# A change to a kernel

A Trainium2 kernel in raw Bass. Each change is traced through the code before it is run; then its result is given, and at the end why.

## The inputs

From the reference program:

~~~python
kernel_name = 'mk_seq_postln_d4_jaxref_r8_fc1d3a'
~~~

The reference program's inputs, by name, type and shape:

~~~text
L0_attn_x: float32 [4, 512, 128]
L0_attn_w_qkv: float32 [128, 384]
L0_attn_ln_w: float32 [128]
L0_attn_w_proj: float32 [128, 128]
L0_ffn_router_weight: float32 [16, 128]
L0_ffn_e_bias: float32 [16]
L0_ffn_gate_w: float32 [16, 64, 128]
L0_ffn_up_w: float32 [16, 64, 128]
L0_ffn_down_w: float32 [16, 128, 64]
L0_ffn_sh_gate_w: float32 [128, 128]
L0_ffn_sh_up_w: float32 [128, 128]
L0_ffn_sh_down_w: float32 [128, 128]
L1_attn_Wq: float32 [24, 128]
L1_attn_Wk: float32 [24, 128]
L1_attn_Wv: float32 [128, 128]
L1_attn_Wo: float32 [128, 128]
L1_attn_scale: float32 []
L1_ffn_w_g: float32 [128, 8]
L1_ffn_c_fc: float32 [8, 128, 512]
L1_ffn_c_proj: float32 [8, 512, 128]
L2_attn_w_aq: float32 [128, 8, 128]
L2_attn_w_ak: float32 [128, 8, 128]
L2_attn_w_av: float32 [128, 8, 128]
L2_attn_w_ao: float32 [8, 128, 128]
L2_ffn_positions: int32 [128]
L2_ffn_theta: float32 [32]
L2_ffn_gamma1: float32 [128]
L2_ffn_gamma2: float32 [128]
L2_ffn_q_w: float32 [128, 1024]
L2_ffn_q_b: float32 [1024]
L2_ffn_k_w: float32 [128, 1024]
L2_ffn_k_b: float32 [1024]
L2_ffn_v_w: float32 [128, 1024]
L2_ffn_v_b: float32 [1024]
L2_ffn_o_w: float32 [1024, 128]
L2_ffn_o_b: float32 [128]
L2_ffn_router_w: float32 [128, 31]
L2_ffn_router_b: float32 [31]
L2_ffn_sh_w1: float32 [128, 128]
L2_ffn_sh_b1: float32 [128]
L2_ffn_sh_w2: float32 [128, 128]
L2_ffn_sh_b2: float32 [128]
L2_ffn_re_w1: float32 [31, 128, 128]
L2_ffn_re_b1: float32 [31, 128]
L2_ffn_re_w2: float32 [31, 128, 128]
L2_ffn_re_b2: float32 [31, 128]
L3_attn_W_in: float32 [512, 128]
L3_attn_conv_w: float32 [256, 1, 4]
L3_attn_conv_b: float32 [256]
L3_attn_W_gates: float32 [512, 256]
L3_attn_b_gates: float32 [512]
L3_attn_forget_base: float32 [256]
L3_attn_W_out: float32 [128, 256]
L3_attn_gamma1: float32 [128]
L3_attn_gamma2: float32 [128]
L3_attn_W_grow: float32 [512, 128]
L3_attn_W_shrink: float32 [128, 256]
L3_ffn_task_ids: int32 [4]
L3_ffn_gw1: float32 [128, 256]
L3_ffn_gb1: float32 [256]
L3_ffn_gw2: float32 [256, 8]
L3_ffn_gb2: float32 [8]
L3_ffn_We1: float32 [8, 128, 256]
L3_ffn_be1: float32 [8, 256]
L3_ffn_We2: float32 [8, 256, 128]
L3_ffn_be2: float32 [8, 128]
L3_ffn_Ws1: float32 [128, 256]
L3_ffn_bs1: float32 [256]
L3_ffn_Ws2: float32 [256, 128]
L3_ffn_bs2: float32 [128]
~~~

## The kernel

This version passes the check below. Parts that the changes do not touch are left out, as marked.

~~~python
from contextlib import ExitStack
import numpy as np
import concourse.bass as bass
from concourse import mybir
F32 = mybir.dt.float32
BF16 = mybir.dt.bfloat16
U32 = mybir.dt.uint32
F32R = mybir.dt.float32r
ACT = mybir.ActivationFunctionType
ALU = mybir.AluOpType
AX = mybir.AxisListType
P = 128
B = 4
T = 512
N = B * T
NT = N // P
QT = T // P
NEG = -1.0e30
EXPERTS = 8
CAPACITY = int(2 * 1.25 * N / EXPERTS)
# ... lines 21 to 23 left out
def cols(c, n=T):
    return bass.ds(c * n, n)
class Stage:
    def __init__(self, core, name):
        self.core, self.nc, self.name = core, core.nc, name
# ... lines 29 to 36 left out
    def sb(self, name, shape, dtype=F32):
        return self.ctx.enter_context(self.nc.sbuf_tensor(f"{self.name}_{name}", shape, dtype))
    def sem(self, name):
        self.sems.append(self.nc.alloc_semaphore(f"{self.name}_{name}"))
        return self.sems[-1]
class Steps:
    def __init__(self, engine, sem, base=0):
        self.engine, self.sem, self.base, self.n = engine, sem, base, 0
# ... lines 45 to 49 left out
    def sync(self, sp):
        pass
    def tensor_early(self, pe):
        pass
    def tensor(self, pe, out_ready):
        pass
    def scalar(self, act):
        pass
    def vector(self, dve, b):
        pass
class Core:
    def __init__(self, nc, ctx, dram):
        self.nc, self.dram = nc, dram
        self.spent = []
        def sb(name, shape, dtype=F32):
            return ctx.enter_context(nc.sbuf_tensor(name, shape, dtype))
        self.x = sb("x_fm", [P, N])
        self.sum = sb("sum_fm", [P, N])
        self.psum = ctx.enter_context(nc.psum_tensor("psum", [P, 8, T], F32))
        self.ident = sb("ident", [P, P])
# ... lines 70 to 74 left out
        self.maskb = sb("maskb", [P, P], BF16)
# ... lines 76 to 79 left out
    core.spent = []
def keep_busy(core, pe, bank, n):
    for _ in range(n):
        core.nc.tensor.matmul(core.psum[:, bank, 0:T // 2], core.mean_w[:], core.rope_tables[:, 0, 0:T // 2], start=True, stop=True)
# ... lines 84 to 90 left out
    tables, scale = core.rope_tables, 64 ** -0.5
# ... lines 92 to 98 left out
        ident_loaded, angles_loaded, consts_loaded, tiles_ready, reduced, sin_ready, dve_step = (st.sem(n) for n in (
            "ident_loaded", "angles_loaded", "consts_loaded", "tiles_ready", "reduced", "sin_ready", "dve_step"))
# ... lines 101 to 118 left out
            def _(pe):
                pe.wait_ge(ident_loaded, 16)
                for b in range(B):
                    pe.wait_ge(x_loaded[b], 16)
                    for q in range(QT):
                        last = nc.tensor.transpose(core.psum[:, b, q * P:(q + 1) * P], xt[:, b * QT + q, :], core.ident[:])
                    last.then_inc(tiles_ready, 1)
            @block.scalar
            def _(act):
                for b in range(B):
                    act.wait_ge(tiles_ready, b + 1)
                    nc.scalar.activation(core.x[:, cols(b)], core.psum[:, b, :], ACT.Copy)
                act.wait_ge(reduced, 1)
                nc.scalar.activation(sin, ang[:], ACT.Sin).then_inc(sin_ready, 1)
                nc.scalar.activation(sin_h[:], ang[:], ACT.Sin, scale=0.5).then_inc(sin_ready, 1)
# ... lines 134 to 155 left out
        self.core, self.nc, self.src, self.dst, self.center, self.eps_col, self.gamma, self.src_ready = core, core.nc, src, dst, center, eps_col, gamma, src_ready
# ... lines 157 to 162 left out
    def wait(self, engine, b):
        engine.wait_ge(self.out_ready, b + 1)
# ... lines 165 to 177 left out
        to = self.sq[:, b % 2, :]
# ... lines 179 to 201 left out
    def __init__(self, core, first, second=None, ahead=None):
        self.core, self.first, self.second, self.ahead = core, first, second, ahead or Ahead()
        self.last = second or first
        self.wait = self.last.wait
    def sync(self, sp):
        self.ahead.sync(sp)
    def gpsimd(self, pool):
        if self.second is not None:
            for b in range(B):
                self.second.square(pool, self.core.nc.gpsimd, b)
# ... lines 212 to 259 left out
        head = Head(core, Norm(core, st, name, src, dst, center=True, eps_col=0), ahead=ahead)
        with core.nc.Block() as block:
            @block.sync
            def _(sp):
                head.sync(sp)
            @block.tensor
            def _(pe):
                head.tensor(pe)
            @block.scalar
            def _(act):
                head.scalar(act)
            @block.vector
            def _(dve):
                head.vector(dve)
class StoreFront(Ahead):
    def __init__(self, core, st):
        self.core = core
# ... lines 277 to 280 left out
        nc, core = self.core.nc, self.core
# ... lines 282 to 291 left out
    def vector(self, dve, b):
        if b >= 1:
            self.copy(dve, b - 1)
        if b == B - 1:
            self.copy(dve, b)
    def sync(self, sp):
        for b in range(B):
            sp.wait_ge(self.tiles_out, b + 1)
            sp.dma_start(self.out[:, b * QT:(b + 1) * QT, :], self.xt[:, b * QT:(b + 1) * QT, :]).then_inc(self.stored, 16)
        sp.wait_ge(self.stored, 16 * B)
# ... lines 302 to 312 left out
    def sync(self, sp):
        sp.dma_start(self.wqkv[:], self.dram["l0_wqkv"]).then_inc(self.loaded, 16)
        sp.dma_start(self.wmask[:], self.dram["c_wmask"]).then_inc(self.loaded, 16)
        sp.dma_start(self.vecs[:, 0:1], self.dram["l0_lnw"]).then_inc(self.loaded, 16)
        sp.dma_start(self.vecs[:, 1:5], self.dram["c_headmask"]).then_inc(self.loaded, 16)
        sp.dma_start(self.wproj[:], self.dram["l0_wproj"]).then_inc(self.loaded, 16)
def window_attention(core):
    nc, dram = core.nc, core.dram
    G, HG, W = 4, 4, 4
    L = 32
# ... lines 323 to 337 left out
        p_t = st.sb("p_t", [P, G, QT * HG * L])
# ... lines 339 to 499 left out
                def transpose(c, g):
                    dve.wait_ge(p_ready, G * c + g + 1)
                    nc.vector.transpose(p_t[:, g, :], p_sb[:, g, :]).then_inc(pt_ready, 1)
# ... lines 503 to 539 left out
SENT = -3.0e38
HIT = 3.0e38
PLACES = 4
# ... lines 543 to 546 left out
        self.core, self.x, self.resid = core, x, resid
        self.act_func, self.n_slots, self.ring, self.tiles, self.glu = act_func, n_slots, ring, tiles, glu
# ... lines 549 to 556 left out
        self.w_hi, self.w_lo = (st.sb(f"w_{n}", [P, ring, w_cols], F32R) for n in ("hi", "lo"))
        self.x_hi, self.x_lo = (st.sb(f"x_{n}", [P, N], F32R) for n in ("hi", "lo"))
        self.acc = [core.psum[:, 4 + b, :] for b in range(B)]
        self.w_loaded = [st.sem(f"w{r}_loaded") for r in range(ring)]
        self.x_rounded, self.w_rounded, self.w_split = (st.sem(n) for n in ("x_rounded", "w_rounded", "w_split"))
# ... lines 562 to 571 left out
    def round_x(self, act, head):
        for b in range(B):
            head.wait(act, b)
            self.core.nc.scalar.activation(self.x_hi[:, cols(b)], self.x[:, cols(b)], ACT.Copy).then_inc(self.x_rounded, 1)
# ... lines 576 to 587 left out
    up, tiles, ring, glu, n_slots = ex.up, ex.tiles, ex.ring, ex.glu, ex.n_slots
# ... lines 589 to 597 left out
        hi, lo = (st.sb(n, [P, PLACES, T], F32R) for n in ("hi", "lo"))
# ... lines 599 to 727 left out
                    return {} if ex.b1 is None else {"bias": ex.b1[:, s * tiles + t:s * tiles + t + 1]}
# ... lines 729 to 807 left out
        self.core, self.ex, self.x, self.n_experts = core, ex, x, n_experts
        self.KT = 2 if hid_dram is not None else 1
        self.rw = st.sb("rw", [P, self.KT, n_experts])
        self.bias = st.sb("bias", [P, n_experts])
# ... lines 812 to 825 left out
    def sync(self, sp):
        for to, of in self.loads:
            sp.dma_start(to, of).then_inc(self.loaded, 16)
        for s in range(self.ex.ring):
            self.ex.load_weights(sp, s)
    def tensor(self, pe, out_ready):
        if self.hw is None:
            pe.wait_ge(self.loaded, 16 * len(self.loads))
            for b in range(B):
                pe.wait_ge(out_ready, b + 1)
                for t in range(b * QT, (b + 1) * QT):
                    last = self.core.nc.tensor.matmul(self.logits[:, t, :], self.x[:, t * P:(t + 1) * P], self.rw[:, 0, :], start=True, stop=True)
            last.then_inc(self.logits_ready, 1)
# ... lines 839 to 841 left out
    rw, bias, logits, loaded, logits_ready, loads = front.rw, front.bias, front.logits, front.loaded, front.logits_ready, front.loads
# ... lines 843 to 845 left out
        scores = st.sb("scores", [P, NT, E])
# ... lines 847 to 849 left out
        mask = st.sb("mask", [P, NT, E])
# ... lines 851 to 870 left out
            def _(sp):
                head.sync(sp)
            @block.gpsimd
            def _(pool):
                for s in range(ex.ring):
                    ex.split_weights(pool, s)
                ex.split_x(pool)
# ... lines 878 to 1032 left out
    return Norm(core, st, name, core.sum, core.x, center=True, eps_col=0, **places)
# ... lines 1034 to 1039 left out
        front = RouterFront(core, st, ex, x=core.x, w_dram=d["l0_router"], n_experts=16, bias_dram=d["l0_ebias"], table=([P, 2, 16], d["c_tri"]))
        head = Head(core, layer_norm(core, st, "n0a"), ahead=front)
# ... lines 1042 to 1045 left out
        self.core = core
# ... lines 1047 to 1051 left out
        self.w1_hi, self.w1_lo = (st.sb(f"w1_{n}", [P, EXPERTS, T], F32R) for n in ("hi", "lo"))
# ... lines 1053 to 1060 left out
        for to, name in ((self.rw, "l1_router"), (self.counts, "c_counts"), (self.slot_base, "c_slotbase"), (self.home, "c_home")):
# ... lines 1062 to 1072 left out
    def tensor(self, pe, out_ready):
        pe.wait_ge(self.consts_loaded, 4 * 16)
        for b in range(B):
            pe.wait_ge(out_ready, b + 1)
            for t in range(b * QT, (b + 1) * QT):
                last = self.core.nc.tensor.matmul(self.logits[:, t, :], self.core.x[:, t * P:(t + 1) * P], self.rw[:], start=True, stop=True)
        last.then_inc(self.logits_ready, 1)
def capacity_router(core, front, head, rows, slots, chosen):
    nc = core.nc
    E = EXPERTS
# ... lines 1083 to 1094 left out
            def _(sp):
                head.sync(sp)
            @block.gpsimd
            def _(pool):
                pool.wait_ge(front.consts_loaded, 4 * 16)
                nc.gpsimd.tensor_copy(rows[:, :, :, P:P + 1].bitcast(U32), front.home[:].unsqueeze(3))
                for b in range(B):
                    pool.wait_ge(first_rows, b + 1)
                    tiles = slice(b * QT, (b + 1) * QT)
                    nc.gpsimd.tensor_copy(rows[:, tiles, 1, 0:P], rows[:, tiles, 0, 0:P])
# ... lines 1105 to 1167 left out
def capacity_experts(core, front, rows, slots, chosen, w1_hi, w1_lo):
    nc, dram = core.nc, core.dram
    E = EXPERTS
    J = CAPACITY // P
    HALF = 3
# ... lines 1173 to 1178 left out
        x_hi, x_lo = (st.sb(f"x_{n}", [P, 2, CAPACITY], F32R) for n in ("hi", "lo"))
# ... lines 1180 to 1183 left out
        (sent_first, sent, turned, x_rounded, x_split, hid_psum, hid_ready, out_psum, out_ready, returned, joined) = (st.sem(n) for n in (
            "sent_first", "sent", "turned", "x_rounded", "x_split", "hid_psum", "hid_ready", "out_psum", "out_ready", "returned", "joined"))
        (all_rounded, all_split, shares_ready, weight_ready, weight_psum, weight_copied, all_hid_psum, all_hid_ready, all_out_psum, weighed, added) = (
            st.sem(n) for n in ("all_rounded", "all_split", "shares_ready", "weight_ready", "weight_psum", "weight_copied", "all_hid_psum",
                                "all_hid_ready", "all_out_psum", "weighed", "added"))
# ... lines 1189 to 1324 left out
                def round_x(i):
                    for c in range(2):
                        act.wait_ge(turned, 2 * i + c + 1)
                        nc.scalar.activation(x_hi[:, i % 2, bass.ds(firsts[c], widths[c])], x_bank[c], ACT.Copy).then_inc(x_rounded, 1)
# ... lines 1329 to 1420 left out
        front = RouterFront(core, st, ex, x=core.x, w_dram=d["l3_router"], n_experts=8, bias_dram=d["l3_rbias"], hid_dram=d["l3_gw1"],
                            hid_bias_dram=d["l3_gb1"], more_loads=[(b1[:], d["l3_b1"]), (b2[:], d["l3_b2"])])
        head = Head(core, layer_norm(core, st, "n3a"), ahead=front)
        router(core, "r3", "softmax_top", front, head, top=2, gates_t=gt, ex=ex)
        experts(core, "e3", ex)
def rope_attention(core, name, front, head, *, x, heads):
    nc = core.nc
    G = 8
    NU = B * G
    RING = 5
    AHEAD = 2
    biased = front.v_bias is not None
    w, w_loaded, tables, tables_loaded, v_bias, o_bias = front.w, front.w_loaded, front.tables, front.tables_loaded, front.v_bias, front.o_bias
    merged = heads == 1
    dv = P // heads
    half = dv // 2
    halves = [(lo, lo + half if lo // half % 2 == 0 else lo - half) for lo in range(0, P, half)]
    order = (3, 0, 2, 1)
    per_unit = QT * heads
    n_items = NU * per_unit
    steps = NU * QT
    qk_cols = P + 1 if biased else P
    v_at, o_at = 2 * qk_cols, 2 * qk_cols + P
    copy_on_dve = [(j % 2 == 0 if heads == 2 else order[j % QT] in (3, 0)) for j in range(n_items)]
# ... lines 1445 to 1448 left out
    with Stage(core, name) as st:
        raw, swapped, rot = (st.sb(n, [P, 2, T]) for n in ("raw", "swapped", "rot"))
        qs, ks = (st.sb(n, [P, 3, T]) for n in "qk")
        vs = st.sb("v", [P, 4, QT, P])
        wvo = st.sb("wvo", [P, G, P]) if merged else None
        w_hi, w_lo = (st.sb(f"w_{n}", [P, G, 2, P], F32R) for n in ("hi", "lo"))
        x_hi, x_lo = (st.sb(f"x_{n}", [P, N], F32R) for n in ("hi", "lo"))
        w_rounded, w_split, x_rounded, x_split = (st.sem(n) for n in ("w_rounded", "w_split", "x_rounded", "x_split"))
# ... lines 1457 to 1465 left out
        cos_ready = [st.sem(f"{n}_cos_ready") for n in "qk"]
# ... lines 1467 to 1471 left out
        mask_zeroed, mask_set = st.sem("mask_zeroed"), st.sem("mask_set")
        ring = [core.psum[:, k, :] for k in range(RING)]
        misc = [core.psum[:, RING + k, :] for k in range(2)]
# ... lines 1475 to 1477 left out
        with nc.Block() as block:
# ... lines 1479 to 1518 left out
            def _(pe):
                def project_q(V):
# ... lines 1521 to 1534 left out
                def project_k(V):
# ... lines 1536 to 1550 left out
                def prepare():
# ... lines 1552 to 1562 left out
                def scores(K):
# ... lines 1564 to 1575 left out
                def transpose(K, h):
                    j, q = K * heads + h, order[K % QT]
                    pe.wait_ge(probs_ready, j + 1)
                    for k in range(q + 1):
                        last = nc.tensor.transpose(ring[j % RING][:, k * P:(k + 1) * P], probs[:, j % 4, k * P:(k + 1) * P], core.ident[:])
                    last.then_inc(pt_psum, 1)
                def values(U, key_tiles):
# ... lines 1583 to 1592 left out
                    for k in key_tiles:
                        for h in range(heads):
                            d = slice(h * dv, (h + 1) * dv)
                            stationary = vs[:, b, k, :] if merged else vs[:, U % 4, k, d]
                            last = nc.tensor.matmul(misc[1][d, k * P:T], stationary, p_t[:, U % 2, h, k, k * P:T], start=k == 0, stop=k == QT - 1,
                                                    skip_group_check=True)
# ... lines 1599 to 1617 left out
                def between(U, slot):
# ... lines 1619 to 1662 left out
            def _(act):
                def unrotated(V, j):
# ... lines 1665 to 1669 left out
                    at = (j + 1) * qk_cols - 1
                    bias = {"bias": w[:, g, at:at + 1]} if biased else {}
                    nc.scalar.activation(raw[:, j, :], misc[j], ACT.Identity, **bias).then_inc(raw_ready[j], 1)
                def exponential(K):
# ... lines 1674 to 1676 left out
                    for j, h in step_items(K):
# ... lines 1678 to 1680 left out
                        nc.scalar.activation(probs[:, j % 4, 0:(q + 1) * P], ring[j % RING][:, 0:(q + 1) * P], ACT.Exp, scale=-1.0,
                                             bias=nmax[:, j % 8:j % 8 + 1], accum_out=rsum[:, U % 2, q, h:h + 1]).then_inc(probs_ready, 1)
                def copy_t(K):
# ... lines 1684 to 1696 left out
                def round_w(g):
                    act.wait_ge(w_loaded[g], 16)
                    pair = w[:, g, 0:2 * qk_cols].rearrange("p (j n) -> p j n", j=2)[:, :, 0:P]
                    nc.scalar.activation(w_hi[:, g, :, :], pair, ACT.Copy).then_inc(w_rounded, 1)
                def round_x(b):
                    head.wait(act, b)
                    nc.scalar.activation(x_hi[:, cols(b)], x[:, cols(b)], ACT.Copy).then_inc(x_rounded, 1)
# ... lines 1704 to 1727 left out
            def _(dve):
                def cosine(V, j):
                    dve.wait_ge(raw_ready[j], V + 1)
                    if V >= 1:
                        dve.wait_ge(qk_ready, 2 * V - 1 + j)
                    nc.vector.tensor_tensor(rot[:, j, :], raw[:, j, :], tables[:, 2 * j, :], ALU.mult).then_inc(cos_ready[j], 1)
                def copy_v(V):
# ... lines 1735 to 1738 left out
                    bias = v_bias[:, g * P:(g + 1) * P].unsqueeze(1).to_broadcast([P, QT, P])
                    nc.vector.tensor_tensor(vs[:, V % 4, :, :], misc[0].rearrange("p (t d) -> p t d", d=P), bias, ALU.add).then_inc(v_ready, 1)
                def prepare():
                    for k, to in enumerate([vs[:, b, :, :].rearrange("p t d -> p (t d)") for b in range(B)]
                                           + [wvo[:, 4 * k:4 * k + 4, :].rearrange("p g d -> p (g d)") for k in range(2)]):
                        dve.wait_ge(prep_psum, k + 1)
                        nc.vector.tensor_copy(to, (ring + [acc])[k]).then_inc(prep_done, 1)
                def maximum(K, which=slice(None)):
                    q = order[K % QT]
                    for j, h in step_items(K)[which]:
# ... lines 1749 to 1752 left out
                        nc.vector.tensor_tensor_reduce(s, s, mask[:, (QT - 1 - q) * P:], scale=-1.0, scalar=-SENT, op0=ALU.add, op1=ALU.min,
                                                       accum_out=nmax[:, j % 8:j % 8 + 1]).then_inc(max_ready, 1)
                def copy_t(K):
                    U, q = K // QT, order[K % QT]
                    for j, h in step_items(K):
                        if copy_on_dve[j]:
# ... lines 1759 to 1761 left out
                            nc.vector.tensor_copy(p_t[:, U % 2, h, 0:q + 1, q * P:(q + 1) * P],
                                                  ring[j % RING][:, 0:(q + 1) * P].rearrange("p (k n) -> p k n", n=P)).then_inc(copied_dve, 1)
                def inverse_sums(U):
                    dve.wait_ge(probs_ready, per_unit * (U + 1))
                    if U >= 2:
                        dve.wait_ge(wide_ready, U - 1)
                    nc.vector.reciprocal(rinv[:, U % 2, :, :], rsum[:, U % 2, :, :]).then_inc(rinv_ready, 1)
                def normalise(U):
                    dve.wait_ge(values_done, heads * (U + 1))
                    dve.wait_ge(r_copied, U + 1)
                    if U >= 2:
                        dve.wait_ge(out_done, U - 1)
                    nc.vector.tensor_tensor(y[:, U % 2, :], misc[1], r_sb[:], ALU.mult).then_inc(y_ready, 1)
                def add_out(b):
                    dve.wait_ge(out_done, (b + 1) * G)
                    if biased:
                        nc.vector.scalar_tensor_tensor(core.sum[:, cols(b)], acc, o_bias[:], x[:, cols(b)], ALU.add, ALU.add).then_inc(sum_done, 1)
                    else:
                        nc.vector.tensor_tensor(core.sum[:, cols(b)], acc, x[:, cols(b)], ALU.add).then_inc(sum_done, 1)
                def low_w(g):
                    dve.wait_ge(w_rounded, g + 1)
                    pair = w[:, g, 0:2 * qk_cols].rearrange("p (j n) -> p j n", j=2)[:, :, 0:P]
                    nc.vector.tensor_tensor(w_lo[:, g, :, :], pair, w_hi[:, g, :, :].bitcast(F32), ALU.subtract).then_inc(w_split, 1)
                def low_x(b):
                    dve.wait_ge(x_rounded, b + 1)
                    nc.vector.tensor_tensor(x_lo[:, cols(b)], x[:, cols(b)], x_hi[:, cols(b)].bitcast(F32), ALU.subtract).then_inc(x_split, 1)
                nc.vector.memset(mask[:], 0.0).then_inc(mask_zeroed, 1)
                dve.wait_ge(mask_zeroed, 1)
                nc.vector.tensor_copy(mask[:, T - P:T], core.maskb[:]).then_inc(mask_set, 1)
                head.vector(dve)
                dve.wait_ge(mask_set, 1)
                low_x(0)
                for g in range(AHEAD + 1):
                    low_w(g)
                dve.wait_ge(tables_loaded, 32 if biased else 16)
                for V in range(AHEAD):
                    cosine(V, 0)
                    if merged:
                        cosine(V, 1)
                    else:
                        copy_v(V)
                if merged:
                    prepare()
                maximum(0)
                for K in range(steps):
                    U, n = K // QT, K % QT
                    if K + 1 == steps:
                        copy_t(K)
                    elif heads == 2 and n == QT - 1:
                        maximum(K + 1, slice(0, 1))
                        copy_t(K)
                        maximum(K + 1, slice(1, 2))
                    else:
                        maximum(K + 1)
                        copy_t(K)
                    if n == 0 and U >= 1:
                        inverse_sums(U - 1)
                    if n == 0 and U >= 2 and (U - 1) % G == 0:
                        add_out((U - 1) // G - 1)
                    if n == 1 and U + AHEAD < NU:
                        cosine(U + AHEAD, 0)
                        if merged:
                            cosine(U + AHEAD, 1)
                        else:
                            copy_v(U + AHEAD)
                    if n == 1 and U + AHEAD + 1 < G:
                        low_w(U + AHEAD + 1)
                    if n == 1 and 1 <= U < B:
                        low_x(U)
                    if n == 2 and U >= 1:
                        normalise(U - 1)
# ... lines 1833 to 1838 stand in the diff
        self.w_dram, self.table_dram, self.v_bias_dram, self.o_bias_dram = w_dram, table_dram, v_bias_dram, o_bias_dram
        qk_cols = P + 1 if biased else P
        self.w = st.sb(f"{name}_w", [P, self.G, 2 * qk_cols + 2 * P])
        self.tables = tables if tables is not None else st.sb(f"{name}_tables", [P, 4, T])
        self.v_bias = st.sb(f"{name}_v_bias", [P, self.G * P]) if biased else None
        self.o_bias = st.sb(f"{name}_o_bias", [P, 1]) if biased else None
        self.w_loaded = [st.sem(f"{name}_w{g}_loaded") for g in range(self.G)]
        self.tables_loaded = st.sem(f"{name}_tables_loaded")
    def sync(self, sp):
        sp.dma_start(self.w[:, 0, :], self.w_dram[0]).then_inc(self.w_loaded[0], 16)
        if self.table_dram is not None:
            sp.dma_start(self.tables[:], self.table_dram).then_inc(self.tables_loaded, 16)
        if self.v_bias is not None:
            sp.dma_start(self.v_bias[:], self.v_bias_dram.partition_broadcast(P)).then_inc(self.tables_loaded, 16)
            sp.dma_start(self.o_bias[:], self.o_bias_dram).then_inc(self.tables_loaded, 16)
        for g in range(1, self.G):
            sp.dma_start(self.w[:, g, :], self.w_dram[g]).then_inc(self.w_loaded[g], 16)
def attn2(core):
# ... lines 1857 to 1863 stand in the diff
        high = st.sb("high", [P, 4, T], BF16)
        rest = st.sb("rest", [P, 4, T])
        middle = st.sb("middle", [P, 4, T], BF16)
        (proj_ready, high_ready, rest_ready, middle_ready, parts_dve, parts_pool, v_psum, v_zero, v_ones) = (
            st.sem(n) for n in ("proj_ready", "high_ready", "rest_ready", "middle_ready", "parts_dve", "parts_pool", "v_psum", "v_zero", "v_ones"))
        items = [(b, kind, g) for b in range(B) for kind in range(2) for g in range(2)]
        ps = [core.psum[:, k, :] for k in range(4)]
        def wait_parts(engine, n):
            engine.wait_ge((parts_dve, parts_pool)[n % 2], n // 2 + 1)
        with nc.Block() as block:
            @block.sync
            def _(sp):
                head.sync(sp)
            @block.tensor
            def _(pe):
# ... lines 1879 to 1881 left out
                for n, (b, kind, g) in enumerate(items):
                    if kind == 0 and g == 0:
                        head.wait(pe, b)
# ... lines 1885 to 1888 left out
                    nc.tensor.matmul(ps[n % 4], w_wide[:, kind, g, :], core.x[:, cols(b)], start=True, stop=True).then_inc(proj_ready, 1)
                    if kind == 1 and g == 1:
                        for t in range(QT):
                            at = b * T + t * P
                            last = nc.tensor.matmul(core.psum[:, 4 + b, t * P:(t + 1) * P], core.x[:, at:at + P], wv[:], start=True, stop=True)
                        last.then_inc(v_psum, 1)
                pe.wait_ge(rest_ready, len(items) - 3)
                keep_busy(core, pe, 0, 9)
            @block.scalar
            def _(act):
                def high_of(n):
                    kind = items[n][1]
                    act.wait_ge(proj_ready, n + 1)
                    if n >= 4:
                        act.wait_ge(rest_ready, n - 3)
                    bias = {"bias": part_cols[:, 4:5]} if kind == 1 else {}
                    nc.scalar.activation(high[:, n % 4, :], ps[n % 4], ACT.Identity, **bias).then_inc(high_ready, 1)
                def middle_of(n):
# ... lines 1907 to 1910 left out
                    nc.scalar.activation(middle[:, n % 4, :], rest[:, n % 4, :], ACT.Identity,
                                         scale=part_cols[:, 2 * kind + 1:2 * kind + 2]).then_inc(middle_ready, 1)
# ... lines 1913 to 1920 left out
            def _(pool):
                nc.gpsimd.memset(v_aug[:], 0.0).then_inc(v_zero, 1)
                for n in range(1, len(items), 2):
                    b, kind, g = items[n]
                    pool.wait_ge(middle_ready, n + 1)
                    to = (q_parts, k_parts)[kind][:, g, cols(b)]
                    nc.gpsimd.tensor_tensor(to, middle[:, n % 4, :], rest[:, n % 4, :], ALU.add).then_inc(parts_pool, 1)
# ... lines 1928 to 1953 left out
def direction_attention(core, q_parts, k_parts, v_aug, w_out, sum_spread, out_loaded, following):
    nc = core.nc
    H = 4
# ... lines 1957 to 1960 left out
    with Stage(core, "a1") as st:
        mask_wide = st.sb("mask_wide", [P, QT, P], BF16)
        tops = st.sb("tops", [P, 2, H, QT, 4])
        nmax = st.sb("nmax", [P, QT, H])
# ... lines 1965 to 1991 left out
        with nc.Block() as block:
# ... lines 1993 to 2017 left out
            def _(pe):
# ... lines 2019 to 2063 left out
                def values(s):
# ... lines 2065 to 2267 left out
class HawkFront(Ahead):
    def __init__(self, core, st):
        d = core.dram
        C, K = 2, 4
# ... lines 2272 to 2282 left out
    def sync(self, sp):
        for to, of in self.loads:
            sp.dma_start(to[:], of).then_inc(self.loaded, 16)
# ... lines 2286 to 2293 left out
def recurrence(core, front, head, xn, x2):
    nc = core.nc
    K = 4
# ... lines 2297 to 2320 left out
            def _(sp):
                head.sync(sp)
# ... lines 2323 to 2681 left out
~~~

## The check

Each version is built for the chip and then run in the instruction-level simulator with its race detector on. The run must end, and the outputs must be finite and agree with the reference within bounds. A version can fail by a data race, a semaphore race, a deadlock, NaN or inf, wrong values, a read of memory that it has not written, or a refusal by the build. The simulator fills memory that was never written with NaN and refuses most reads of bytes that still belong to an earlier tile.

## Change 1, to the kernel above

~~~diff
--- before.py
+++ after.py
@@ -1833,6 +1833,384 @@
                 inverse_sums(NU - 1)
                 normalise(NU - 1)
                 add_out(B - 1)
+def token_attention(core, name, front, head, *, x):
+    nc = core.nc
+    G = 8
+    NU = B * G
+    RING = 5
+    AHEAD = 3
+    w, w_loaded, tables, tables_loaded = front.w, front.w_loaded, front.tables, front.tables_loaded
+    half = P // 2
+    halves = [(0, half), (half, 0)]
+    order = (3, 0, 2, 1)
+    steps = NU * QT
+    v_at, o_at = 2 * P, 3 * P
+    blocks = 2 * NT
+    copy_on_dve = (3, 0)
+    def copies(K, on_dve):
+        return sum((order[k % QT] in copy_on_dve) == on_dve for k in range(K + 1))
+    def block_of(U):
+        return U + QT - 1
+    def blocks_before(U):
+        b, g = U // G, U % G
+        return 8 * b + (4 if g < 4 else 8)
+    with Stage(core, name) as st:
+        raw, swapped, rot = (st.sb(n, [P, 2, T]) for n in ("raw", "swapped", "rot"))
+        qs, ks = (st.sb(n, [P, 3, T]) for n in "qk")
+        total = st.sb("total", [P, B, QT, P])
+        xw = st.sb("xw", [P, QT, G, P])
+        wvo_hi, wvo_lo = (st.sb(f"wvo_{n}", [P, G, P], F32R) for n in ("hi", "lo"))
+        w_hi, w_lo = (st.sb(f"w_{n}", [P, G, 2, P], F32R) for n in ("hi", "lo"))
+        x_hi, x_lo = (st.sb(f"x_{n}", [P, N], F32R) for n in ("hi", "lo"))
+        mask = st.sb("mask", [P, T])
+        probs = st.sb("probs", [P, 4, T])
+        p_t = st.sb("p_t", [P, 2, QT, T])
+        nmax = st.sb("nmax", [P, 8])
+        rsum, rinv = (st.sb(n, [P, 2, QT]) for n in ("rsum", "rinv"))
+        y = st.sb("y", [P, 2, QT, P])
+        swap_loaded = [st.sem(f"{n}_swapped") for n in "qk"]
+        raw_ready = [st.sem(f"{n}_raw_ready") for n in "qk"]
+        cos_ready = [st.sem(f"{n}_cos_ready") for n in "qk"]
+        (w_rounded, w_split, x_rounded, x_split, wvo_rounded, wvo_split, mask_zeroed, mask_set, proj_ready, prep_psum, sin_ready, qk_ready,
+         s_ready, max_ready, probs_ready, pt_psum, copied_dve, copied_act, rinv_ready, xw_psum, xw_ready, values_done, y_ready, added,
+         turned, sum_done) = (st.sem(n) for n in (
+             "w_rounded", "w_split", "x_rounded", "x_split", "wvo_rounded", "wvo_split", "mask_zeroed", "mask_set", "proj_ready", "prep_psum",
+             "sin_ready", "qk_ready", "s_ready", "max_ready", "probs_ready", "pt_psum", "copied_dve", "copied_act", "rinv_ready",
+             "xw_psum", "xw_ready", "values_done", "y_ready", "added", "turned", "sum_done"))
+        total_set = [st.sem(f"{n}_total_set") for n in ("even", "odd")]
+        ring = [core.psum[:, k, :] for k in range(RING)]
+        misc = [core.psum[:, RING + k, :] for k in range(2)]
+        val = core.psum[:, 7, :]
+        with nc.Block() as block:
+            @block.sync
+            def _(sp):
+                head.sync(sp)
+                for V in range(NU):
+                    for j in range(2):
+                        sp.wait_ge(raw_ready[j], V + 1)
+                        if V >= 1:
+                            sp.wait_ge(qk_ready, 2 * V - 1 + j)
+                        for lo, hi in halves:
+                            sp.dma_start(swapped[hi:hi + half, j, :], raw[lo:lo + half, j, :]).then_inc(swap_loaded[j], 16)
+            @block.gpsimd
+            def _(pool):
+                def rotate(V):
+                    for j, to in enumerate((qs, ks)):
+                        pool.wait_ge(swap_loaded[j], (V + 1) * 32)
+                        nc.gpsimd.tensor_tensor(swapped[:, j, :], swapped[:, j, :], tables[:, 2 * j + 1, :], ALU.mult).then_inc(sin_ready, 1)
+                        pool.wait_ge(sin_ready, 2 * V + j + 1)
+                        pool.wait_ge(cos_ready[j], V + 1)
+                        if V >= 3:
+                            pool.wait_ge(s_ready, QT * (V - 2))
+                        nc.gpsimd.tensor_tensor(to[:, V % 3, :], rot[:, j, :], swapped[:, j, :], ALU.add).then_inc(qk_ready, 1)
+                def accumulate(U):
+                    b = U // G
+                    pool.wait_ge(y_ready, U + 1)
+                    if U % G == 0:
+                        pool.wait_ge(total_set[b % 2], b // 2 + 1)
+                    else:
+                        pool.wait_ge(added, U)
+                    nc.gpsimd.tensor_tensor(total[:, b, :, :], total[:, b, :, :], y[:, U % 2, :, :], ALU.add).then_inc(added, 1)
+                head.gpsimd(pool)
+                pool.wait_ge(tables_loaded, 16)
+                for V in range(NU):
+                    rotate(V)
+                    if V >= AHEAD:
+                        accumulate(V - AHEAD)
+                for U in range(NU - AHEAD, NU):
+                    accumulate(U)
+            @block.tensor
+            def _(pe):
+                def project_q(V):
+                    b, g = V // G, V % G
+                    if V < G:
+                        pe.wait_ge(w_split, g + 1)
+                    if g == 0:
+                        pe.wait_ge(x_split, b + 1)
+                    if V > AHEAD:
+                        pe.wait_ge(xw_ready, min(V, blocks))
+                    elif V == AHEAD:
+                        pe.wait_ge(xw_ready, QT)
+                    if V >= 1:
+                        pe.wait_ge(raw_ready[0], V)
+                    nc.tensor.matmul(misc[0], w_hi[:, g, 0, :], x_hi[:, cols(b)], start=True, stop=False)
+                    nc.tensor.matmul(misc[0], w_lo[:, g, 0, :], x_hi[:, cols(b)], start=False, stop=False)
+                    nc.tensor.matmul(misc[0], w_hi[:, g, 0, :], x_lo[:, cols(b)], start=False, stop=True).then_inc(proj_ready, 1)
+                def project_k(V):
+                    b, g = V // G, V % G
+                    if V >= 1:
+                        pe.wait_ge(raw_ready[1], V)
+                    if V > G + AHEAD:
+                        pe.wait_ge(sum_done, (V - AHEAD - 2) // G)
+                    nc.tensor.matmul(misc[1], w_hi[:, g, 1, :], x_hi[:, cols(b)], start=True, stop=False)
+                    nc.tensor.matmul(misc[1], w_lo[:, g, 1, :], x_hi[:, cols(b)], start=False, stop=False)
+                    nc.tensor.matmul(misc[1], w_hi[:, g, 1, :], x_lo[:, cols(b)], start=False, stop=True).then_inc(proj_ready, 1)
+                def prepare():
+                    head.wait(pe, B - 1)
+                    for k, bank in enumerate((ring[4], val)):
+                        for g in range(4 * k, 4 * k + 4):
+                            if g >= 1:
+                                pe.wait_ge(w_loaded[g], 16)
+                            last = nc.tensor.matmul(bank[:, g % 4 * P:(g % 4 + 1) * P], w[:, g, v_at:v_at + P], w[:, g, o_at:o_at + P], start=True, stop=True)
+                        last.then_inc(prep_psum, 1)
+                    for b in range(B):
+                        for t in range(QT):
+                            last = nc.tensor.transpose(ring[b][:, t * P:(t + 1) * P], x[:, b * T + t * P:b * T + (t + 1) * P], core.ident[:])
+                        last.then_inc(prep_psum, 1)
+                def block_bank(m):
+                    return val if m in (0, 2) else misc[0]
+                def head_block(m):
+                    b, h, t = m // 8, m % 8 // 4, m % 4
+                    to, at = block_bank(m), slice(b * T + t * P, b * T + (t + 1) * P)
+                    if m == 0:
+                        pe.wait_ge(wvo_split, 2)
+                    elif m < QT:
+                        pe.wait_ge(xw_ready, m - 1)
+                    if to is not val:
+                        pe.wait_ge(raw_ready[0], max(m, AHEAD))
+                    nc.tensor.matmul(to, x_hi[:, at], wvo_hi[:, 4 * h:4 * h + 4, :].rearrange("p g d -> p (g d)"), start=True, stop=False)
+                    nc.tensor.matmul(to, x_hi[:, at], wvo_lo[:, 4 * h:4 * h + 4, :].rearrange("p g d -> p (g d)"), start=False, stop=False)
+                    nc.tensor.matmul(to, x_lo[:, at], wvo_hi[:, 4 * h:4 * h + 4, :].rearrange("p g d -> p (g d)"), start=False, stop=True).then_inc(xw_psum, 1)
+                def scores(K):
+                    U, q = K // QT, order[K % QT]
+                    if K % QT == 0:
+                        pe.wait_ge(qk_ready, 2 * U + 2)
+                    if K >= RING:
+                        on_dve = order[(K - RING) % QT] in copy_on_dve
+                        pe.wait_ge(copied_dve if on_dve else copied_act, copies(K - RING, on_dve))
+                    elif K < B:
+                        pe.wait_ge(total_set[K % 2], K // 2 + 1)
+                    else:
+                        pe.wait_ge(wvo_split, 1)
+                    nc.tensor.matmul(ring[K % RING][:, 0:(q + 1) * P], qs[:, U % 3, q * P:(q + 1) * P], ks[:, U % 3, 0:(q + 1) * P],
+                                     start=True, stop=True).then_inc(s_ready, 1)
+                def transpose(K):
+                    q = order[K % QT]
+                    pe.wait_ge(probs_ready, K + 1)
+                    for k in range(q + 1):
+                        last = nc.tensor.transpose(ring[K % RING][:, k * P:(k + 1) * P], probs[:, K % 4, k * P:(k + 1) * P], core.ident[:])
+                    last.then_inc(pt_psum, 1)
+                def values(U, queries):
+                    g = U % G
+                    if queries[0] == QT - 1:
+                        pe.wait_ge(xw_ready, blocks_before(U))
+                        if U >= 1:
+                            pe.wait_ge(y_ready, U)
+                        pe.wait_ge(copied_dve, 2 * (U + 1))
+                        pe.wait_ge(copied_act, 2 * (U + 1))
+                    for q in queries:
+                        for k in range(q + 1):
+                            last = nc.tensor.matmul(val[:, q * P:(q + 1) * P], p_t[:, U % 2, k, q * P:(q + 1) * P], xw[:, k, g, :],
+                                                    start=k == 0, stop=k == q, skip_group_check=True)
+                    if queries[-1] == 0:
+                        last.then_inc(values_done, 1)
+                def turn_back(b):
+                    pe.wait_ge(added, G * (b + 1))
+                    if b + 1 < B:
+                        pe.wait_ge(raw_ready[1], G * (b + 1) + 1 + AHEAD)
+                    for t in range(QT):
+                        last = nc.tensor.transpose(misc[1][:, t * P:(t + 1) * P], total[:, b, t, :], core.ident[:])
+                    last.then_inc(turned, 1)
+                def between(U, n):
+                    V = U + AHEAD
+                    if n == 0 and U == 0:
+                        head_block(0)
+                    if n == 1:
+                        if U == 0:
+                            head_block(1)
+                            head_block(2)
+                        elif block_of(U) < blocks:
+                            head_block(block_of(U))
+                        if U >= 1:
+                            values(U - 1, (3,))
+                    if n == 2:
+                        if U == 0:
+                            head_block(3)
+                        else:
+                            values(U - 1, (2, 1, 0))
+                        if U > 1 and U % G == 1:
+                            turn_back(U // G - 1)
+                    if n == 3 and V < NU:
+                        project_q(V)
+                        project_k(V)
+                head.tensor(pe)
+                keep_busy(core, pe, 6, 5)
+                for V in range(AHEAD - 1):
+                    project_q(V)
+                    project_k(V)
+                prepare()
+                pe.wait_ge(raw_ready[1], AHEAD - 1)
+                keep_busy(core, pe, 6, 6)
+                project_q(AHEAD - 1)
+                project_k(AHEAD - 1)
+                scores(0)
+                for K in range(steps):
+                    U, n = K // QT, K % QT
+                    if K + 1 < steps:
+                        scores(K + 1)
+                    transpose(K)
+                    between(U, n)
+                for n in range(QT - 1):
+                    between(NU, n)
+                keep_busy(core, pe, 0, 8)
+                turn_back(B - 1)
+                keep_busy(core, pe, 0, 3)
+            @block.scalar
+            def _(act):
+                def unrotated(V, j):
+                    act.wait_ge(proj_ready, 2 * V + j + 1)
+                    if V >= 1:
+                        act.wait_ge(swap_loaded[j], V * 32)
+                        act.wait_ge(cos_ready[j], V)
+                    nc.scalar.activation(raw[:, j, :], misc[j], ACT.Identity).then_inc(raw_ready[j], 1)
+                def exponential(K):
+                    U, q = K // QT, order[K % QT]
+                    if K % QT == 0 and U >= 2:
+                        act.wait_ge(rinv_ready, U - 1)
+                    act.wait_ge(max_ready, K + 1)
+                    if K >= 4:
+                        act.wait_ge(pt_psum, K - 3)
+                    nc.scalar.activation(probs[:, K % 4, 0:(q + 1) * P], ring[K % RING][:, 0:(q + 1) * P], ACT.Exp, scale=-1.0,
+                                         bias=nmax[:, K % 8:K % 8 + 1], accum_out=rsum[:, U % 2, q:q + 1]).then_inc(probs_ready, 1)
+                def copy_t(K):
+                    U, q = K // QT, order[K % QT]
+                    if q not in copy_on_dve:
+                        act.wait_ge(pt_psum, K + 1)
+                        if U >= 2:
+                            act.wait_ge(values_done, U - 1)
+                        nc.scalar.activation(p_t[:, U % 2, 0:q + 1, q * P:(q + 1) * P],
+                                             ring[K % RING][:, 0:(q + 1) * P].rearrange("p (k n) -> p k n", n=P), ACT.Copy).then_inc(copied_act, 1)
+                def copy_block(m):
+                    b, h, t = m // 8, m % 8 // 4, m % 4
+                    act.wait_ge(xw_psum, m + 1)
+                    if b >= 1:
+                        act.wait_ge(values_done, 8 * (b - 1) + 4 * (h + 1))
+                    bank = val if m in (0, 2) else misc[0]
+                    nc.scalar.activation(xw[:, t, 4 * h:4 * h + 4, :].rearrange("p g d -> p (g d)"), bank, ACT.Copy).then_inc(xw_ready, 1)
+                def round_w(g):
+                    act.wait_ge(w_loaded[g], 16)
+                    pair = w[:, g, 0:2 * P].rearrange("p (j n) -> p j n", j=2)
+                    nc.scalar.activation(w_hi[:, g, :, :], pair, ACT.Copy).then_inc(w_rounded, 1)
+                def round_x(b):
+                    head.wait(act, b)
+                    nc.scalar.activation(x_hi[:, cols(b)], x[:, cols(b)], ACT.Copy).then_inc(x_rounded, 1)
+                head.scalar(act)
+                round_x(0)
+                for g in range(AHEAD):
+                    round_w(g)
+                for V in range(AHEAD - 1):
+                    unrotated(V, 0)
+                    unrotated(V, 1)
+                for k, bank in enumerate((ring[4], val)):
+                    act.wait_ge(prep_psum, k + 1)
+                    nc.scalar.activation(wvo_hi[:, 4 * k:4 * k + 4, :].rearrange("p g d -> p (g d)"), bank, ACT.Copy).then_inc(wvo_rounded, 1)
+                for b in range(1, B, 2):
+                    act.wait_ge(prep_psum, 2 + b + 1)
+                    nc.scalar.activation(total[:, b, :, :].rearrange("p t d -> p (t d)"), ring[b], ACT.Copy).then_inc(total_set[1], 1)
+                exponential(0)
+                for K in range(steps):
+                    U, n = K // QT, K % QT
+                    if K + 1 < steps:
+                        exponential(K + 1)
+                    copy_t(K)
+                    if n == 0 and U + AHEAD - 1 < NU:
+                        unrotated(U + AHEAD - 1, 0)
+                        unrotated(U + AHEAD - 1, 1)
+                    if U == 0 and n < 3:
+                        for m in ((0,), (1, 2), (3,))[n]:
+                            copy_block(m)
+                    if n == 1 and U + AHEAD < G:
+                        round_w(U + AHEAD)
+                    if n == 1 and 1 <= U < B:
+                        round_x(U)
+                    if n == 2 and U >= 1 and block_of(U) < blocks:
+                        copy_block(block_of(U))
+            @block.vector
+            def _(dve):
+                def cosine(V, j):
+                    dve.wait_ge(raw_ready[j], V + 1)
+                    if V >= 1:
+                        dve.wait_ge(qk_ready, 2 * V - 1 + j)
+                    nc.vector.tensor_tensor(rot[:, j, :], raw[:, j, :], tables[:, 2 * j, :], ALU.mult).then_inc(cos_ready[j], 1)
+                def maximum(K):
+                    q = order[K % QT]
+                    dve.wait_ge(s_ready, K + 1)
+                    if K >= 8:
+                        dve.wait_ge(probs_ready, K - 7)
+                    s = ring[K % RING][:, 0:(q + 1) * P]
+                    nc.vector.tensor_tensor_reduce(s, s, mask[:, (QT - 1 - q) * P:], scale=-1.0, scalar=-SENT, op0=ALU.add, op1=ALU.min,
+                                                   accum_out=nmax[:, K % 8:K % 8 + 1]).then_inc(max_ready, 1)
+                def copy_t(K):
+                    U, q = K // QT, order[K % QT]
+                    if q in copy_on_dve:
+                        dve.wait_ge(pt_psum, K + 1)
+                        if U >= 2:
+                            dve.wait_ge(values_done, U - 1)
+                        nc.vector.tensor_copy(p_t[:, U % 2, 0:q + 1, q * P:(q + 1) * P],
+                                              ring[K % RING][:, 0:(q + 1) * P].rearrange("p (k n) -> p k n", n=P)).then_inc(copied_dve, 1)
+                def inverse_sums(U):
+                    dve.wait_ge(probs_ready, QT * (U + 1))
+                    if U >= 2:
+                        dve.wait_ge(y_ready, U - 1)
+                    nc.vector.reciprocal(rinv[:, U % 2, :], rsum[:, U % 2, :]).then_inc(rinv_ready, 1)
+                def normalise(U):
+                    dve.wait_ge(values_done, U + 1)
+                    dve.wait_ge(rinv_ready, U + 1)
+                    if U >= 2:
+                        dve.wait_ge(added, U - 1)
+                    nc.vector.tensor_tensor(y[:, U % 2, :, :], val.rearrange("p (t d) -> p t d", d=P),
+                                            rinv[:, U % 2, :].unsqueeze(2).to_broadcast([P, QT, P]), ALU.mult).then_inc(y_ready, 1)
+                def sum_out(b):
+                    dve.wait_ge(turned, b + 1)
+                    nc.vector.tensor_copy(core.sum[:, cols(b)], misc[1]).then_inc(sum_done, 1)
+                def low_w(g):
+                    dve.wait_ge(w_rounded, g + 1)
+                    pair = w[:, g, 0:2 * P].rearrange("p (j n) -> p j n", j=2)
+                    nc.vector.tensor_tensor(w_lo[:, g, :, :], pair, w_hi[:, g, :, :].bitcast(F32), ALU.subtract).then_inc(w_split, 1)
+                def low_x(b):
+                    dve.wait_ge(x_rounded, b + 1)
+                    nc.vector.tensor_tensor(x_lo[:, cols(b)], x[:, cols(b)], x_hi[:, cols(b)].bitcast(F32), ALU.subtract).then_inc(x_split, 1)
+                nc.vector.memset(mask[:], 0.0).then_inc(mask_zeroed, 1)
+                dve.wait_ge(mask_zeroed, 1)
+                nc.vector.tensor_copy(mask[:, T - P:T], core.maskb[:]).then_inc(mask_set, 1)
+                head.vector(dve)
+                dve.wait_ge(mask_set, 1)
+                low_x(0)
+                for g in range(AHEAD):
+                    low_w(g)
+                dve.wait_ge(tables_loaded, 16)
+                for V in range(AHEAD - 1):
+                    cosine(V, 0)
+                    cosine(V, 1)
+                for k, bank in enumerate((ring[4], val)):
+                    dve.wait_ge(wvo_rounded, k + 1)
+                    nc.vector.tensor_tensor(wvo_lo[:, 4 * k:4 * k + 4, :].rearrange("p g d -> p (g d)"), bank,
+                                            wvo_hi[:, 4 * k:4 * k + 4, :].rearrange("p g d -> p (g d)").bitcast(F32), ALU.subtract).then_inc(wvo_split, 1)
+                for b in range(0, B, 2):
+                    dve.wait_ge(prep_psum, 2 + b + 1)
+                    nc.vector.tensor_copy(total[:, b, :, :].rearrange("p t d -> p (t d)"), ring[b]).then_inc(total_set[0], 1)
+                maximum(0)
+                for K in range(steps):
+                    U, n = K // QT, K % QT
+                    if K + 1 < steps:
+                        maximum(K + 1)
+                    copy_t(K)
+                    if n == 0 and U >= 1:
+                        inverse_sums(U - 1)
+                    if n == 1 and U + AHEAD - 1 < NU:
+                        cosine(U + AHEAD - 1, 0)
+                        cosine(U + AHEAD - 1, 1)
+                    if n == 1 and U + AHEAD < G:
+                        low_w(U + AHEAD)
+                    if n == 1 and 1 <= U < B:
+                        low_x(U)
+                    if n == 2 and U >= 1:
+                        normalise(U - 1)
+                    if n == 3 and U > 1 and U % G == 1:
+                        sum_out(U // G - 1)
+                inverse_sums(NU - 1)
+                normalise(NU - 1)
+                sum_out(B - 1)
 class RopeFront(Ahead):
     def __init__(self, core, st, name, *, w_dram, biased, tables=None, table_dram=None, v_bias_dram=None, o_bias_dram=None):
         self.G = 8
@@ -1857,7 +2235,7 @@
     with Stage(core, "a2f") as st:
         front = RopeFront(core, st, "a2", w_dram=core.dram["l2_heads"], biased=False, table_dram=core.dram["c_rope2"])
         head = Head(core, layer_norm(core, st, "n1f", xc=(5, 3, 4, 7), var=(0, 1)), ahead=front)
-        rope_attention(core, "a2", front, head, x=core.x, heads=1)
+        token_attention(core, "a2", front, head, x=core.x)
 def direction_scores(core, head, w_wide, wv, part_cols, q_parts, k_parts, v_aug, scores_loaded):
     nc = core.nc
     with Stage(core, "a1p") as st:
~~~

### Trace

1. Inventory.
- The first hunk adds `token_attention`. PSUM: `ring` in banks 0 to 4, `misc` in 5 and 6, `val` in 7. New SBUF: `total`, `xw`, `wvo_hi/lo`, `y`, `p_t`, and others. New semaphores include `xw_ready`, `xw_psum`, `added`, `turned`, `sum_done` and `total_set`. AHEAD is 3, NU 32, steps 128, blocks 32. Its programs run on sync, gpsimd, PE, ACT and DVE.
- The second hunk makes `attn2` call `token_attention` in place of `rope_attention(..., heads=1)`.

2. Does it fit and are the operands legal? In KiB per partition:
- 12 for raw, swapped and rot, and 12 for qs and ks
- 8 for total, 16 for xw, 8 for wvo
- 16 for w_hi/lo and 16 for x_hi/lo
- 2 for mask, 8 for probs, 16 for p_t, 4 for y

That is about 118. With x and sum (16), the front's weights (16) and its tables (8) it is about 158, with usable SBUF about 208 and the norm's buffers unseen. Every gpsimd operand (`swapped`, `tables`, `rot`, `qs`, `ks`, `total`, `y`) is in SBUF. Each matmul output is 512 fp32 or fewer, one bank. DVE operations have at most one PSUM tensor input, as the Trainium skill's PSUM page demands. No refusal is visible.

3. Preparation. `prepare` waits `head.wait(pe, B - 1)`, then fills bank 4 and bank 7 (`prep_psum` 1, 2) and banks 0 to 3 (3 to 6). ACT copies `wvo_hi` before DVE, through `wvo_rounded`, subtracts from the same bank. ACT takes `total` for b=1,3 and DVE for b=0,2, in different banks. `scores(0..3)` wait `total_set[K % 2]` at 1,1,2,2 and `scores(4)` waits `wvo_split` 1. Each first overwrite of a ring bank is therefore behind its reader. `total` is written in full before `accumulate`, which waits `total_set[b % 2]`.

4. First blocks, U=0. `head_block(0)` goes to bank 7 after `wvo_split` 2. `head_block(1)` goes to bank 5 after `raw_ready[0]` 3, which `unrotated(2, 0)` gives at ACT's K=0. `head_block(2)` waits `xw_ready` 1, so block 0 has left bank 7. `head_block(3)` waits `xw_ready` 2, so block 1 has left bank 5. At n=3, `project_q(3)` waits `xw_ready` QT=4, when all of blocks 0 to 3 have been copied. This part holds, and ACT reaches each copy without waiting on a later PE instruction.

5. Next trip, U=1. `block_of(1)` is 4. At n=1 PE issues `head_block(4)`, with `block_bank(4)` = `misc[0]`, bank 5. It waits `raw_ready[0]` max(4,3)=4, so `project_q(3)`'s result has been read. ACT copies it at K=6 (n=2): `copy_block(4)`, whose increment takes `xw_ready` from 4 to 5. At n=3 PE issues `project_q(4)` into `misc[0]`, after `pe.wait_ge(xw_ready, min(V, blocks))` with V=4. The value 4 was already reached by block 3. Does another wait cover the copy?

6. Candidates before `project_q(4)`:
- `raw_ready[0]` 4 is `unrotated(3, 0)`, ACT at K=4, before the copy.
- `w_split` 5 needs `round_w(4)`, ACT at K=5, also before.
- `values(0, ...)` waits `xw_ready` 4 and `copied_act` 2, both from U=0.
- `scores(8)` waits `qk_ready` 6 and `copied_act` at copies(3, False)=2.
- `transpose(7)` waits `probs_ready` 8. ACT issues `exponential(7)` at K=6 as `exponential(K + 1)`, ahead of `copy_t(6)` and `copy_block(4)`.

None follows `copy_block(4)`. After `probs_ready` 8, ACT still has `copy_t(6)` and the block copy to run, while PE needs only its transpose before writing bank 5. The PSUM page says that TensorE writing and ScalarE reading one bank and quadrant at once is a collision. Here nothing orders the read of block 4 with the overwrite.

7. A middle and the last trip. At U=5, V=8, block 8 raises `xw_ready` to 9 and PE waits 8; the g=0 wait `x_split` 2 depends on `round_x(1)` from U=1 and does not help. At U=28, V=31, block 31 raises the count to 32 and PE waits 31. So the short wait repeats at every V from 4 to 31.

8. Bank 6 and `sum_done`. `turn_back(0)` runs at U=9, n=2, after `added` 8 and `raw_ready[1]` 8+1+3=12, so `project_k(11)` has been read. DVE's `sum_out(0)` comes at U=9, n=3. `project_k(12)` also comes at U=9, n=3: V > 11 holds, and the wait is `sum_done` at (12-3-2)//8 = 0. The first demand of 1 is at V=13. Its other wait, `raw_ready[1]` 12, is older than the turn. Thus bank 6 can be overwritten while `sum_out(0)` reads it, a second unordered pair.

9. Is there a deadlock before U=1, n=3? `project_q(3)` wants `w_split` 4, from `low_w(3)` at DVE K=1, which needs `round_w(3)` at ACT K=1; both lie ahead of any dependence on V=3. `values(0, (3,))` wants `copied_act` 2 and `copied_dve` 2, which come from ACT's K=2 and 3 and DVE's K=0 and 1. Transposes 2 and 3 precede `values(0, ...)`, so these arrive. `xw_ready` 4 follows `head_block(3)` at n=2. Pool's `rotate(3)` wants `s_ready` 4, given at U=0. No cycle appears.

10. Softmax and value path. The copies of `p_t` fill every chunk k ≤ q that `values` reads, and no other is read. `rinv` is guarded by `y_ready` and `rsum` by `rinv_ready`. The U=0 `values` start behind `xw_ready` 4, covering the t=0..3 blocks of heads 0 to 3. `blocks_before(4)` is 8, reached at U=4. No unwritten read appears.

11. Weighing. The earliest fault is bank 5 at U=1, where a PE write and ACT's read of block 4 are unordered on every schedule. Bank 6 at U=9 is the second. Wrong values could follow, but the race detector should meet the unordered accesses first. The forecast is a data race.

Verdict before the run: it fails with a data race (chance of passing: 4 in 100).

### Result

The version failed with a data race.

~~~text
PsumBankConflict: PSUM bank conflict (core 0): PE WRITE(psum) and the earlier Activation READ(psum) both use PSUM bank 5, partitions 0-31, and nothing orders them: the earlier instruction is Activation instruction #453 and engine PE is only synchronized with Activation instructions through #451.
Prior Instruction I-8640 : ACT Activation wait:S[a2_xw_psum]>=5 out=[dt.float32@a2_xw_set+512:[[4096, 128], [1, 512]]] in=[dt.float32@psum_set+2560:[[4096, 128], [1, 512]], 0, 1, 0] func=ActivationFunctionType.Copy  update:S[a2_xw_ready]++1
Current Instruction I-6985 :  PE Matmult wait:S[a2_q_raw_ready]>=4 out=[dt.float32@psum_set+2560:[[4096, 128], [1, 512]]] in=[dt.float32r@a2_x_hi_set:[[2048, 128], [1, 512]], dt.float32r@a2_w_hi_set+1024:[[2048, 128], [1, 128]]] start_tensor_calc=True stop_tensor_calc=False tile_size=(128, 128) tile_position=(0, 0) 
~~~

## Trying a fix

Steps 5 and 6 found it: ACT #453, waiting `xw_psum` 5, is `copy_block(4)`; PE, at `raw_ready[0]` 4, is `project_q(4)`, ordered only through #451. The repair needs count V + 1. Step 8's bank 6 slip likewise needs `sum_done` 1 at V=12.

~~~diff
--- before.py
+++ after.py
@@ -1929,5 +1929,5 @@
                         pe.wait_ge(x_split, b + 1)
                     if V > AHEAD:
-                        pe.wait_ge(xw_ready, min(V, blocks))
+                        pe.wait_ge(xw_ready, min(V + 1, blocks))
                     elif V == AHEAD:
                         pe.wait_ge(xw_ready, QT)
@@ -1942,5 +1942,5 @@
                         pe.wait_ge(raw_ready[1], V)
                     if V > G + AHEAD:
-                        pe.wait_ge(sum_done, (V - AHEAD - 2) // G)
+                        pe.wait_ge(sum_done, (V - AHEAD - 1) // G)
                     nc.tensor.matmul(misc[1], w_hi[:, g, 1, :], x_hi[:, cols(b)], start=True, stop=False)
                     nc.tensor.matmul(misc[1], w_lo[:, g, 1, :], x_hi[:, cols(b)], start=False, stop=False)
~~~

`project_q(V)` now follows the copy of block V, and the count ends at 32 for V=31. `project_k` asks for `sum_done` 1, 2 and 3 at V=12, 20 and 28, behind the matching `sum_out`. Neither copy waits for a PE instruction after these projections, so no cycle appears. The remaining risk is a fault that the first one hid, in the left-out head or in the numerical result. Chance of passing: 89 in 100.

The patched version passed the check.

The run confirms that the two edits together pass; the patched version was not run on a chip. They cure the fault and add no order beyond what the banks need: each wait now counts the copy that reads the bank. PE gives up overlapping `project_q` with the block copy and `project_k` with `sum_out`. The bank 6 edit was not run alone, so it rests on the code's arithmetic.

## Why change 1 failed

A bank's next writer must be ordered after its last reader. Here a wait on `xw_ready` can give that order, and for block V the count that the reader's own increment gives is V + 1. The Trainium skill's PSUM page gives the bank rule. On a chip an overlapping read mostly returns wrong data, and an early overwrite would put projection values into `xw`. Before the change `attn2` ran `rope_attention`, without these head blocks; the waits of its `project_q` and `project_k` are left out.

The trace in hindsight. The forecast was right. Steps 5 and 6 decided it, and they hold.

Step 8's second fault stands in the failing code too. The first run stopped before that pair, so no message shows it. The patched version mends it with `(V - AHEAD - 1) // G`, which is 1 at V = 12.

The build reached the check, which settles step 2's refusal doubt; its space total did not include the norm's buffers, which are not printed. The first run stopped too early to confirm steps 9 and 10 for later trips. The patched version ran to the end and passed, so it met no deadlock and no unwritten read there.

To carry over. When a PSUM bank is written again, compute the semaphore count that the last reader's own increment gives, and check at the first steady trip that the next writer waits for it or for something ordered after that read. Do the same for each shared bank at the first trip where its wait formula should become 1.
